# A change to a kernel

A Trainium2 kernel in raw Bass. Each change is traced through the code before it is run; then its result is given, and at the end why.

## The inputs

From the reference program:

~~~python
kernel_name = 'mk_prb_d1_jaxref_r4_26b9dd'
~~~

The reference program's inputs, by name, type and shape:

~~~text
L0_attn_x: float32 [2, 2048, 256]
L0_attn_context: float32 [2, 512, 256]
L0_attn_Wqkvu: float32 [1024, 256]
L0_attn_bqkvu: float32 [1024]
L0_attn_Wout: float32 [256, 256]
L0_attn_bout: float32 [256]
L0_attn_theta: float32 [16, 1, 16]
L0_attn_ln_w: float32 [256]
L0_attn_ln_b: float32 [256]
L0_ffn_W_r: float32 [256, 256]
L0_ffn_W_k: float32 [256, 256]
L0_ffn_W_v: float32 [256, 256]
L0_ffn_mu_r: float32 [256]
L0_ffn_mu_k: float32 [256]
~~~

## The kernel

This version passes the check below. Parts that the changes do not touch are left out, as marked.

~~~python
from contextlib import ExitStack
import concourse.bass as bass
import numpy as np
from concourse import mybir
F32 = mybir.dt.float32
F32R = mybir.dt.float32r
U32 = mybir.dt.uint32
ALU = mybir.AluOpType
ACT = mybir.ActivationFunctionType
P = 128
EPS = 1e-5
TWO_PI_HI = 6.28125
TWO_PI_LO = float(np.float32(2 * np.pi - 6.28125))
INV_TWO_PI = float(np.float32(1 / (2 * np.pi)))
ROUND = float(1.5 * 2**23)
PI_BELOW = 3.1415925
def lrpe_block_kernel(nc, x, w_qkvu_t, b_qkvu, w_out_t, b_out, theta, ln_w, ln_b,
                      w_r_t, w_k_t, w_v_t, mu_r, mu_k, consts, out):
    B, N, D = x.shape
    C = D // P
    BLK = 512
    T = BLK // P
    NP = N // BLK
    NT = N // P
    G = 64
    SMALL_LOADS = 8
    assert B == 2 and D == 2 * P and T == 4
    x_v = x.rearrange("b (p t i) c -> b p i t c", t=T, i=P)
    out_v = out.rearrange("b (p t i) c -> b p i t c", t=T, i=P)
    with ExitStack() as ctx:
        def sb(name, shape, dt=F32, stack=None):
            return (stack or ctx).enter_context(nc.sbuf_tensor(name, shape, dt))
        def sem(name):
            return ctx.enter_context(nc.semaphore(name))
# ... lines 35 to 73 left out
        b_raw = q_t[0:1, 0, 0, 0:D]
        two = ExitStack()
        kv_bd = sb("kv_bd", [P, B, 2, C, P], stack=two)
        q_rot = sb("q_rot", [P, 2, C, BLK], stack=two)
        diff = sb("diff", [P, C, BLK], stack=two)
        x_mix = sb("x_mix", [P, C, BLK], stack=two)
        xk_hi = sb("xk_hi", [P, C, BLK], F32R, stack=two)
        xk_lo = sb("xk_lo", [P, C, BLK], F32R, stack=two)
        xr_hi = sb("xr_hi", [P, C, BLK], F32R, stack=two)
        xr_lo = sb("xr_lo", [P, C, BLK], F32R, stack=two)
        k_relu = sb("k_relu", [P, BLK], stack=two)
        k_sq = sb("k_sq", [P, BLK], stack=two)
        ka_hi = sb("ka_hi", [P, C, BLK], F32R, stack=two)
        ka_lo = sb("ka_lo", [P, C, BLK], F32R, stack=two)
        z = sb("z", [P, T, D], stack=two)
        z_aff = sb("z_aff", [P, C, BLK], stack=two)
        u_in = sb("u_in", [P, C, BLK], stack=two)
        gated = sb("gated", [P, C, BLK], stack=two)
        g_hi = sb("g_hi", [P, C, BLK], F32R, stack=two)
        g_lo = sb("g_lo", [P, C, BLK], F32R, stack=two)
        r_tanh = sb("r_tanh", [P, T, D], stack=two)
        y = sb("y", [P, B, T, D], stack=two)
        x_res = sb("x_res", [P, T, D], stack=two)
        b_out_bc = sb("b_out_bc", [P, D], stack=two)
        two.close()
        u_dram = nc.dram_tensor("u_dram", [B, C, P, N], F32, kind="Internal").ap()
        bank = [ctx.enter_context(nc.psum_tensor(f"bank{i}", [P, BLK], F32)) for i in range(4)]
        pair_a = ctx.enter_context(nc.psum_tensor("pair_a", [P, 2, BLK], F32))
        pair_b = ctx.enter_context(nc.psum_tensor("pair_b", [P, 2, BLK], F32))
        k_ps, v_ps, rot_ps, kv_ps = bank
        xn_ps, qu_ps = pair_a, pair_b
        r_ps, kf_ps, vf_ps, w_ps = bank
        o_ps, z_ps = pair_a, pair_b
        x_loaded = [sem(f"x_loaded{b}") for b in range(B)]
        w_loaded = [sem("w_kv_loaded"), sem("w_qu_loaded")]
        consts_loaded = sem("consts_loaded")
        small_loaded = sem("small_loaded")
        mix_loaded = sem("mix_loaded")
        bout_loaded = sem("bout_loaded")
        zeroed = sem("zeroed")
        w_hi_ready, w_lo_ready = sem("w_hi_ready"), sem("w_lo_ready")
        dve_step = sem("dve_step")
        pool_step = sem("pool_step")
# ... lines 117 to 130 left out
        k_rot_ready = sem("k_rot_ready")
        kv_done, kv_added = sem("kv_done"), sem("kv_added")
        rot_ready = sem("rot_ready")
        rot_transposed, rot_t_ready = sem("rot_transposed"), sem("rot_t_ready")
        kv_bd_zeroed = sem("kv_bd_zeroed")
        kv_turned, kv_bd_ready = sem("kv_turned"), sem("kv_bd_ready")
        diff_ready = sem("diff_ready")
        xk_raw_ready, xk_split = sem("xk_raw_ready"), sem("xk_split")
# ... lines 139 to 143 left out
        z_transposed = sem("z_transposed")
        aff_ready, gated_ready = sem("aff_ready"), sem("gated_ready")
        kf_done, relu_done, k_sq_ready = sem("kf_done"), sem("relu_done"), sem("k_sq_ready")
        ka_hi_ready, ka_lo_ready = sem("ka_hi_ready"), sem("ka_lo_ready")
        g_hi_ready, g_lo_ready = sem("g_hi_ready"), sem("g_lo_ready")
        u_loaded = sem("u_loaded")
        r_done, tanh_ready = sem("r_done"), sem("tanh_ready")
        vf_done, rv_ready = sem("vf_done"), sem("rv_ready")
        w_done, y_ready = sem("w_done"), sem("y_ready")
        res_loaded = sem("res_loaded")
        xb_ready, y_part = sem("xb_ready"), sem("y_part")
        stored = [sem(f"stored{b}") for b in range(B)]
        block = ctx.enter_context(nc.Block())
        def turns(eng, body):
            body(0, False)
            with eng.Fori(1, NP - 1) as p:
                body(p, False)
            body(NP - 1, True)
        def wait_for(eng, semaphore, count):
            if not (isinstance(count, int) and count <= 0):
                eng.wait_ge(semaphore, count)
        def unit(p, b):
            return 2 * p + b
        def next_unit(p, b):
            return (p, 1) if b == 0 else (p + 1, 0)
        def unit_before(p, b):
            return (p, 0) if b == 1 else (p - 1, 1)
        def has_before(p, b):
            return not (isinstance(p, int) and p == 0 and b == 0)
        def tokens(p, shift=0):
            return bass.ds(p * BLK + shift, BLK)
        @block.sync
        def _(sp):
            sp.dma_start(x_in[:, 0], x_v[0, 0]).then_inc(x_loaded[0], 16)
            w_v = w_qkvu_t.rearrange("(c p) n -> p c n", p=P)
            sp.dma_start(w_raw[:, :, 0:2 * D], w_v[:, :, 0:2 * D]).then_inc(w_loaded[0], 16)
            sp.dma_start(x_in[:, 1], x_v[1, 0]).then_inc(x_loaded[1], 16)
            sp.dma_start(w_raw[:, :, 2 * D:], w_v[:, :, 2 * D:]).then_inc(w_loaded[1], 16)
            sp.wait_ge(w_hi_ready, 2)
            sp.wait_ge(w_lo_ready, 2)
            for i, w in enumerate((w_r_t, w_k_t, w_v_t, w_out_t)):
                sp.dma_start(mix_raw[:, i], w.rearrange("(c p) n -> p c n", p=P)).then_inc(mix_loaded, 16)
            def phase1(p, last):
                for b in range(B):
                    u = unit(p, b)
                    if not last:
                        sp.wait_ge(xn_transposed, u + 1)
                        sp.dma_start(x_in[:, b], x_v[b, bass.ds(p + 1, 1)].rearrange("o i t c -> i (o t) c")
                                     ).then_inc(x_loaded[b], 16)
                    sp.wait_ge(u_ready, 2 * u + 2)
                    sp.dma_start(u_dram[b, :, :, tokens(p)].rearrange("c p n -> p c n"), u_out[:, b]
                                 ).then_inc(u_spilled[b], 16)
            turns(sp, phase1)
            for b in range(B):
                sp.wait_ge(u_spilled[b], 16 * NP)
            sp.wait_ge(kv_added, B * NP)
            sp.dma_start(b_out_bc[:], b_out.to_broadcast([P, D])).then_inc(bout_loaded, 16)
            def store(p, b, u):
                sp.wait_ge(y_ready, 2 * u + 2)
                sp.dma_start(out_v[b, bass.ds(p, 1)].rearrange("o i t c -> i (o t) c"), y[:, b]
                             ).then_inc(stored[b], 16)
            def phase2(p, last):
                for b in range(B):
                    u = unit(p, b)
                    wait_for(sp, y_part, 2 * u)
                    sp.dma_start(x_res[:], x_v[b, bass.ds(p, 1)].rearrange("o i t c -> i (o t) c")
                                 ).then_inc(res_loaded, 16)
                    wait_for(sp, gated_ready, 2 * u)
                    sp.dma_start(u_in[:], u_dram[b, :, :, tokens(p)].rearrange("c p n -> p c n")
                                 ).then_inc(u_loaded, 16)
                    if has_before(p, b):
                        store(*unit_before(p, b), u - 1)
            turns(sp, phase2)
            store(NP - 1, B - 1, B * NP - 1)
            for b in range(B):
                sp.wait_ge(stored[b], 16 * NP)
        @block.gpsimd
        def _(pool):
            nc.gpsimd.memset(neg_half[:], -0.5).then_inc(pool_step, 1)
            nc.gpsimd.memset(kv_acc[:], 0.0).then_inc(zeroed, 1)
            nc.gpsimd.memset(xn_t[:, :, :, 0:1], 0.0).then_inc(zeroed, 1)
            nc.gpsimd.memset(neg_one[:], -1.0).then_inc(pool_step, 1)
            nc.gpsimd.memset(eps[:], EPS).then_inc(pool_step, 1)
            pool.wait_ge(pool_step, 3)
            def rstd_of(b, ready, base):
                nc.gpsimd.tensor_tensor(rstd[:, b], mv[:, b, :, 1], eps[:], ALU.add).then_inc(pool_step, 1)
                nc.gpsimd.tensor_tensor(nmr[:, b], mv[:, b, :, 0], neg_one[:], ALU.mult).then_inc(pool_step, 1)
                pool.wait_ge(pool_step, base + 2)
                nc.gpsimd.tensor_tensor(rstd[:, b], rstd[:, b], neg_half[:], ALU.pow).then_inc(pool_step, 1)
                pool.wait_ge(pool_step, base + 3)
                nc.gpsimd.tensor_tensor(nmr[:, b], nmr[:, b], rstd[:, b], ALU.mult).then_inc(ready, 1)
            def phase1(p, last):
                for b in range(B):
                    u = unit(p, b)
                    pool.wait_ge(mv_ready, u + 1)
                    rstd_of(b, rstd_ready, 3 + 3 * u)
                    if isinstance(p, int) and p == 0:
                        half = slice(b * 2 * D, (b + 1) * 2 * D)
                        pool.wait_ge(w_hi_ready, b + 1)
                        nc.gpsimd.tensor_tensor(w_lo[:, :, half], w_raw[:, :, half], w_hi[:, :, half].bitcast(F32),
                                                ALU.subtract).then_inc(w_lo_ready, 1)
            turns(pool, phase1)
            pool.wait_ge(mix_hi_ready, 1)
            nc.gpsimd.tensor_tensor(mix_lo[:], mix_raw, mix_hi[:].bitcast(F32), ALU.subtract).then_inc(mix_lo_ready, 1)
            pool.wait_ge(rot_ready, 2 * NP)
            nc.gpsimd.memset(kv_bd[:], 0.0).then_inc(kv_bd_zeroed, 1)
            pool.wait_ge(mix_lo_ready, 1)
            pool.wait_ge(kv_added, B * NP)
            pool.wait_ge(xn_t_ready, B * NP)
            def make_diff(p, b, u):
                wait_for(pool, xr_raw_ready, u)
                nc.gpsimd.tensor_tensor(diff[:], xn_t[:, :, b, tokens(p, 1)], xn_t[:, :, b, tokens(p)],
                                        ALU.subtract).then_inc(diff_ready, 1)
            def xr_low(u):
                pool.wait_ge(xr_raw_ready, u + 1)
                pool.wait_ge(xr_split, 2 * u + 1)
                nc.gpsimd.tensor_tensor(xr_lo[:], x_mix[:], xr_hi[:].bitcast(F32), ALU.subtract).then_inc(xr_split, 1)
            make_diff(0, 0, 0)
            xr_low(0)
            pool.wait_ge(bout_loaded, 16)
            def phase2(p, last):
                for b in range(B):
                    u = unit(p, b)
                    end = last and b == 1
                    if not end:
                        make_diff(*next_unit(p, b), u + 1)
                    pool.wait_ge(res_loaded, 16 * (u + 1))
                    nc.gpsimd.tensor_tensor(x_res[:], x_res[:], b_out_bc[:].unsqueeze(1).to_broadcast([P, T, D]),
                                            ALU.add).then_inc(xb_ready, 1)
                    pool.wait_ge(mv2_ready, u + 1)
                    rstd_of(b, rstd2_ready, 3 + 3 * B * NP + 3 * u)
                    if not end:
                        xr_low(u + 1)
                    pool.wait_ge(xb_ready, u + 1)
                    for j in range(2):
                        pool.wait_ge(rv_ready, 2 * u + j + 1)
                        nc.gpsimd.tensor_tensor(y[:, b, 2 * j:2 * j + 2], y[:, b, 2 * j:2 * j + 2],
                                                x_res[:, 2 * j:2 * j + 2], ALU.add).then_inc(y_part, 1)
            turns(pool, phase2)
        @block.scalar
        def _(act):
            act.dma_start(const[:], consts).then_inc(consts_loaded, 16)
            act.dma_start(theta_bc[:], theta.to_broadcast([P, D])).then_inc(consts_loaded, 16)
            nc.scalar.preload_act_table_set("silu_and_others")
            act.dma_start(b_raw, b_qkvu[:, 0:D]).then_inc(small_loaded, 16)
            act.dma_start(b_v_bc[:], b_qkvu[:, D:2 * D].to_broadcast([P, D])).then_inc(small_loaded, 16)
            col = lambda a: a.rearrange("o (c p) -> p (o c)", p=P)
            with nc.allow_non_contiguous_dma(reason="six columns of a few hundred bytes"):
                for dst, src in ((bq, col(b_qkvu[:, 2 * D:3 * D])), (bu, col(b_qkvu[:, 3 * D:4 * D])),
                                 (lnw, col(ln_w)), (lnb, col(ln_b)), (mur, col(mu_r)), (muk, col(mu_k))):
                    act.dma_start(dst, src).then_inc(small_loaded, 16)
            def keep_xn_t(p, b, u):
                act.wait_ge(xn_transposed, u + 1)
                nc.scalar.activation(xn_t[:, :, b, tokens(p, 1)], xn_ps[:], ACT.Copy).then_inc(xn_t_ready, 1)
            def sin_cos(n):
                act.wait_ge(angle_step, 7 * (n + 1))
                nc.scalar.activation(rot[:, 1], angle[:, 0], ACT.Sin).then_inc(rot_ready, 1)
                nc.scalar.activation(rot[:, 0], angle[:, 1], ACT.Sin, bias=half_pi[:], scale=-1.0).then_inc(rot_ready, 1)
            def keep_rot_t(p, j, count):
                act.wait_ge(rot_transposed, count + 1)
                nc.scalar.activation(rot_t[:, j // C, j % C, tokens(p)], rot_ps[:], ACT.Copy).then_inc(rot_t_ready, 1)
            for i in range(2):
                act.wait_ge(w_loaded[i], 16)
                half = slice(i * 2 * D, (i + 1) * 2 * D)
                nc.scalar.activation(w_hi[:, :, half], w_raw[:, :, half], ACT.Copy).then_inc(w_hi_ready, 1)
                if i == 0:
                    act.wait_ge(zeroed, 4)
# ... lines 311 to 313 left out
            def phase1(p, last):
                for b in range(B):
# ... lines 316 to 336 left out
                    keep_rot_t(p, 2 * b + 1, 4 * p + 2 * b + 1)
                    if last and b == 0:
                        act.wait_ge(mix_loaded, 16 * 4)
                        nc.scalar.activation(mix_raw[:, 2], mix_raw[:, 2], ACT.Copy, scale=0.5).then_inc(mix_halved, 1)
                        act.wait_ge(mix_halved, 1)
                        nc.scalar.activation(mix_hi[:], mix_raw, ACT.Copy).then_inc(mix_hi_ready, 1)
                if not last:
                    act.wait_ge(k_rot_ready, 2 * unit(p, 1) + 2)
                    sin_cos(p + 1)
            turns(act, phase1)
            def split_xr(u):
                act.wait_ge(xr_raw_ready, u + 1)
                wait_for(act, r_done, 2 * u)
                nc.scalar.activation(xr_hi[:], x_mix[:], ACT.Copy).then_inc(xr_split, 1)
            def split_xk(u):
                act.wait_ge(xk_raw_ready, u + 1)
                wait_for(act, kf_done, 2 * u)
                nc.scalar.activation(xk_hi[:], x_mix[:], ACT.Copy).then_inc(xk_split, 1)
            def gate(u, j):
                act.wait_ge(r_done, 2 * u + j + 1)
                wait_for(act, rv_ready, 2 * u)
                nc.scalar.activation(r_tanh[:, 2 * j:2 * j + 2], r_ps[:].rearrange("p (t n) -> p t n", t=2),
                                     ACT.Tanh, scale=0.5).then_inc(tanh_ready, 1)
            def phase2(p, last):
                for b in range(B):
                    u = unit(p, b)
                    end = last and b == 1
                    for c in range(C):
                        act.wait_ge(kf_done, 2 * u + c + 1)
                        wait_for(act, ka_hi_ready, 2 * u + c)
                        nc.scalar.activation(k_relu[:], kf_ps[:], ACT.Relu).then_inc(relu_done, 1)
                        act.wait_ge(relu_done, 2 * u + c + 1)
                        wait_for(act, ka_lo_ready, 2 * u + c)
                        nc.scalar.activation(k_sq[:], k_relu[:], ACT.Square).then_inc(k_sq_ready, 1)
                        wait_for(act, vf_done, 2 * u)
                        nc.scalar.activation(ka_hi[:, c], k_relu[:], ACT.Square).then_inc(ka_hi_ready, 1)
                    gate(u, 0)
                    if not end:
                        split_xk(u + 1)
                    act.wait_ge(rstd2_ready, u + 1)
                    wait_for(act, z_transposed, u)
                    for t in range(T):
                        ins = nc.scalar.activation(z[:, t], o_ps[:, t // 2, (t % 2) * D:(t % 2 + 1) * D], ACT.Identity,
                                                   bias=nmr[:, b, t:t + 1], scale=rstd[:, b, t:t + 1])
                    ins.then_inc(z_ready, 1)
                    gate(u, 1)
                    for c in range(C):
                        act.wait_ge(z_transposed, u + 1)
                        wait_for(act, gated_ready, 2 * u)
                        nc.scalar.activation(z_aff[:, c], z_ps[:, c], ACT.Identity, bias=lnb[:, c:c + 1],
                                             scale=lnw[:, c:c + 1]).then_inc(aff_ready, 1)
                    if not end:
                        split_xr(u + 1)
                    for c in range(C):
                        act.wait_ge(gated_ready, 2 * u + c + 1)
                        wait_for(act, w_done, 2 * u)
                        nc.scalar.activation(g_hi[:, c], gated[:, c], ACT.Copy).then_inc(g_hi_ready, 1)
            act.wait_ge(kv_added, B * NP)
            split_xk(0)
            split_xr(0)
            turns(act, phase2)
        @block.vector
        def _(dve):
            count = [0]
            def then(ins):
                count[0] += 1
                ins.then_inc(dve_step, 1)
                dve.wait_ge(dve_step, count[0])
            nc.vector.memset(half_pi[:], float(np.float32(np.pi / 2))).then_inc(zeroed, 1)
            nc.vector.memset(ones_r[:].bitcast(F32), 1.0).then_inc(zeroed, 1)
            then(nc.vector.memset(b_row[:].bitcast(F32), 0.0))
            def stats1(p, b, u):
                dve.wait_ge(x_loaded[b], 16 * (p + 1))
                for t in range(T):
                    nc.vector.bn_stats(stats[:, t], x_in[:, b, t]).then_inc(stats_ready, 1)
                dve.wait_ge(stats_ready, T * (u + 1))
                nc.vector.memset(tick[:], 0.0)
                for t in range(T):
                    ins = nc.vector.bn_aggr(mv[:, b, t], stats[:, t])
                ins.then_inc(mv_ready, 1)
            def norm1(b, u):
                dve.wait_ge(rstd_ready, u + 1)
                for t in range(T):
                    ins = nc.vector.tensor_scalar(x_in[:, b, t], x_in[:, b, t], mv[:, b, t, 0:1], rstd[:, b, t:t + 1],
                                                  ALU.subtract, ALU.mult)
                ins.then_inc(xn_ready, 1)
            def split(p, b, u):
                dve.wait_ge(xn_t_ready, u + 1)
                wait_for(dve, u_proj, 2 * (u - 1))
                nc.vector.tensor_copy(xn_hi[:, b], xn_t[:, :, b, tokens(p, 1)]).then_inc(split_ready, 1)
                dve.wait_ge(split_ready, 2 * u + 1)
                nc.vector.tensor_tensor(xn_lo[:, b], xn_t[:, :, b, tokens(p, 1)], xn_hi[:, b].bitcast(F32),
                                        ALU.subtract).then_inc(split_ready, 1)
            ANGLE_STEPS = 7
            def angles(n, first, end):
                a, k = angle[:, 0], angle[:, 1]
                steps = (
# ... lines 434 to 450 left out
            def rotate_k(u, j, b):
                dve.wait_ge(k_silu_ready, 2 * u + j + 1)
                if j == 0:
                    wait_for(dve, kv_done, u)
                for cs in range(2):
                    ins = nc.vector.tensor_tensor(k_rot[:, 2 * j:2 * j + 2, cs], k_silu[:, 2 * j:2 * j + 2],
                                                  rot[:, cs, 2 * j:2 * j + 2], ALU.mult)
                ins.then_inc(k_rot_ready, 1)
            def add_kv(b, u):
                dve.wait_ge(kv_done, u + 1)
                nc.vector.tensor_tensor(kv_acc[:, b], kv_acc[:, b],
                                        kv_ps[:, 0:C * 2 * G].rearrange("p (c s g) -> p c s g", c=C, s=2),
                                        ALU.add).then_inc(kv_added, 1)
            def add_bias_v(u, j):
                dve.wait_ge(v_proj, 2 * u + j + 1)
                wait_for(dve, kv_done, u)
                nc.vector.tensor_tensor(v_sb[:, 2 * j:2 * j + 2], v_ps[:].rearrange("p (t n) -> p t n", t=2),
                                        b_v_bc[:].unsqueeze(1).to_broadcast([P, 2, D]), ALU.add).then_inc(v_ready, 1)
            dve.wait_ge(consts_loaded, 32)
            angles(0, 0, 3)
# ... lines 471 to 475 left out
            then(nc.vector.tensor_copy(b_row[0:1], b_raw))
            nc.vector.tensor_tensor(b_row[32:33], b_raw, b_row[0:1].bitcast(F32), ALU.subtract).then_inc(b_row_ready, 1)
            dve.wait_ge(zeroed, 4)
            split(0, 0, 0)
# ... lines 480 to 504 left out
            for b in range(B):
                dve.wait_ge(kv_turned, b + 1)
                turned = bank[b][:, 0:C * P].rearrange("p (c e) -> p c e", c=C)
                for cs in range(2):
# ... lines 509 to 512 left out
                ins.then_inc(kv_bd_ready, 1)
            def rotate_q(p, b, u, *parts):
                wait_for(dve, o_done, 2 * u)
                for cs in parts:
                    nc.vector.tensor_tensor(q_rot[:, cs], q_t[:, :, b, tokens(p)], rot_t[:, cs, :, tokens(p)],
                                            ALU.mult).then_inc(q_rot_ready, 1)
            def mixed(mu, p, b, u, ready):
                dve.wait_ge(diff_ready, u + 1)
                for c in range(C):
                    ins = nc.vector.scalar_tensor_tensor(x_mix[:, c], diff[:, c], mu[:, c:c + 1],
                                                         xn_t[:, c, b, tokens(p)], ALU.mult, ALU.add)
                ins.then_inc(ready, 1)
            def xk_raw(p, b, u):
                wait_for(dve, xr_split, 2 * u)
                mixed(muk, p, b, u, xk_raw_ready)
            def xk_low(u):
                dve.wait_ge(xk_split, 2 * u + 1)
                nc.vector.tensor_tensor(xk_lo[:], x_mix[:], xk_hi[:].bitcast(F32), ALU.subtract).then_inc(xk_split, 1)
            def xr_raw(p, b, u):
                dve.wait_ge(xk_split, 2 * u + 2)
                mixed(mur, p, b, u, xr_raw_ready)
            def ka_low(u, c):
                dve.wait_ge(k_sq_ready, 2 * u + c + 1)
                dve.wait_ge(ka_hi_ready, 2 * u + c + 1)
                nc.vector.tensor_tensor(ka_lo[:, c], k_sq[:], ka_hi[:, c].bitcast(F32), ALU.subtract
                                        ).then_inc(ka_lo_ready, 1)
            def finish(p, b, u, j):
                dve.wait_ge(w_done, 2 * u + j + 1)
                dve.wait_ge(y_part, 2 * u + j + 1)
                nc.vector.tensor_tensor(y[:, b, 2 * j:2 * j + 2], w_ps[:].rearrange("p (t n) -> p t n", t=2),
                                        y[:, b, 2 * j:2 * j + 2], ALU.add).then_inc(y_ready, 1)
            dve.wait_ge(q_ready, 2 * B * NP)
            dve.wait_ge(u_ready, 2 * B * NP)
            dve.wait_ge(rot_t_ready, 4 * NP)
            xk_raw(0, 0, 0)
            rotate_q(0, 0, 0, 0, 1)
            xk_low(0)
            xr_raw(0, 0, 0)
            def phase2(p, last):
                for b in range(B):
                    u = unit(p, b)
                    end = last and b == 1
                    def gate_v(j):
                        dve.wait_ge(vf_done, 2 * u + j + 1)
                        dve.wait_ge(tanh_ready, 2 * u + j + 1)
                        if j == 0:
                            wait_for(dve, stored[b], 16 * p)
                        nc.vector.scalar_tensor_tensor(y[:, b, 2 * j:2 * j + 2], r_tanh[:, 2 * j:2 * j + 2], 1.0,
                                                       vf_ps[:].rearrange("p (t n) -> p t n", t=2),
                                                       ALU.add, ALU.mult).then_inc(rv_ready, 1)
                    for j in range(2):
                        ka_low(u, j)
                        dve.wait_ge(o_done, 2 * u + j + 1)
                        for i in range(2):
                            nc.vector.bn_stats(stats[:, 2 * j + i], o_ps[:, j, i * D:(i + 1) * D]).then_inc(stats_ready, 1)
                    dve.wait_ge(stats_ready, T * (B * NP + u + 1))
                    nc.vector.memset(tick[:], 0.0)
                    for t in range(T):
                        ins = nc.vector.bn_aggr(mv[:, b, t], stats[:, t])
                    ins.then_inc(mv2_ready, 1)
                    if not end:
                        xk_raw(*next_unit(p, b), u + 1)
                    for j in range(2):
                        if has_before(p, b):
                            finish(*unit_before(p, b), u - 1, j)
                        if not end:
                            rotate_q(*next_unit(p, b), u + 1, j)
                    gate_v(0)
                    if not end:
                        xk_low(u + 1)
                        xr_raw(*next_unit(p, b), u + 1)
                    for c in range(C):
                        dve.wait_ge(aff_ready, 2 * u + c + 1)
                        if c == 0:
                            dve.wait_ge(u_loaded, 16 * (u + 1))
                            wait_for(dve, g_hi_ready, 2 * u)
                        nc.vector.tensor_tensor(gated[:, c], z_aff[:, c], u_in[:, c], ALU.mult).then_inc(gated_ready, 1)
                    gate_v(1)
                    dve.wait_ge(g_hi_ready, 2 * u + 2)
                    nc.vector.tensor_tensor(g_lo[:], gated[:], g_hi[:].bitcast(F32), ALU.subtract).then_inc(g_lo_ready, 1)
            turns(dve, phase2)
            for j in range(2):
                finish(NP - 1, B - 1, B * NP - 1, j)
        @block.tensor
        def _(pe):
            K0, V0, Q0, U0 = 0, D, 2 * D, 3 * D
            def turn_xn(b, u):
                pe.wait_ge(xn_ready, u + 1)
                wait_for(pe, xn_t_ready, u)
                for c in range(C):
                    for t in range(T):
                        ins = nc.tensor.transpose(xn_ps[:, c, t * P:(t + 1) * P], x_in[:, b, t, c * P:(c + 1) * P], ident)
                ins.then_inc(xn_transposed, 1)
            def tile_pair(ps, b, j, w0, bias):
                if bias:
                    nc.tensor.matmul(ps[:], ones_r[:], b_row[:].unsqueeze(1).to_broadcast([P, 2, D]),
                                     start=True, stop=False)
                for i in range(2):
                    t = 2 * j + i
                    for c in range(C):
                        for x_part, w_part in ((xn_hi, w_hi), (xn_hi, w_lo), (xn_lo, w_hi)):
                            ins = nc.tensor.matmul(ps[:, i * D:(i + 1) * D], x_part[:, b, c, t * P:(t + 1) * P],
                                                   w_part[:, c, w0:w0 + D],
                                                   start=not bias and c == 0 and x_part is xn_hi and w_part is w_hi,
                                                   stop=(i == 1 or not bias) and c == C - 1 and x_part is xn_lo)
                return ins
            def channels(ps, b, w0):
                for c in range(C):
                    for w_part, x_part in ((w_hi, xn_hi), (w_lo, xn_hi), (w_hi, xn_lo)):
                        ins = nc.tensor.matmul(ps, w_part[:, c, w0:w0 + P], x_part[:, b, c],
                                               start=c == 0 and w_part is w_hi and x_part is xn_hi,
                                               stop=c == C - 1 and x_part is xn_lo)
                return ins
            def turn_rot(j, count):
                wait_for(pe, rot_t_ready, count)
                for t in range(T):
                    ins = nc.tensor.transpose(rot_ps[:, t * P:(t + 1) * P],
                                              rot[:, j // C, t, (j % C) * P:(j % C + 1) * P], ident)
                ins.then_inc(rot_transposed, 1)
# ... lines 632 to 637 left out
            def phase1(p, last):
                for b in range(B):
# ... lines 640 to 661 left out
                    pe.wait_ge(k_rot_ready, 2 * u + 2)
                    wait_for(pe, kv_added, u)
                    for t in range(T):
                        for c in range(C):
# ... lines 666 to 673 left out
            for b in range(B):
                pe.wait_ge(kv_added, B * NP)
                for c in range(C):
                    ins = nc.tensor.transpose(bank[b][:, c * P:(c + 1) * P],
                                              kv_acc[:, b, c].rearrange("p s g -> p (s g)"), ident)
                ins.then_inc(kv_turned, 1)
            W_R, W_K, W_V, W_O = range(4)
            def rows(ps, x_hi, x_lo, w, j):
                for i in range(2):
                    t = 2 * j + i
                    for c in range(C):
                        for x_part, w_part in ((x_hi, mix_hi), (x_hi, mix_lo), (x_lo, mix_hi)):
                            ins = nc.tensor.matmul(ps[:, i * D:(i + 1) * D], x_part[:, c, t * P:(t + 1) * P],
                                                   w_part[:, w, c],
                                                   start=c == 0 and x_part is x_hi and w_part is mix_hi,
                                                   stop=c == C - 1 and x_part is x_lo)
                return ins
            pe.wait_ge(mix_hi_ready, 1)
            pe.wait_ge(mix_lo_ready, 1)
            def project(u, j):
                pe.wait_ge(g_hi_ready, 2 * u + 2)
                pe.wait_ge(g_lo_ready, u + 1)
                wait_for(pe, y_ready, 2 * u + j)
                rows(w_ps, g_hi, g_lo, W_O, j).then_inc(w_done, 1)
            def phase2(p, last):
                for b in range(B):
                    u = unit(p, b)
                    def attend(j):
                        for i in range(2):
                            t = 2 * j + i
                            for c in range(C):
                                for cs in range(2):
                                    ins = nc.tensor.matmul(o_ps[:, j, i * D + c * P:i * D + (c + 1) * P],
                                                           q_rot[:, cs, c, t * P:(t + 1) * P], kv_bd[:, b, cs, c],
                                                           start=cs == 0, stop=cs == 1)
                        ins.then_inc(o_done, 1)
                    def mix_k(o):
                        wait_for(pe, relu_done, 2 * u + o)
                        for c in range(C):
                            for w_part, x_part in ((mix_hi, xk_hi), (mix_lo, xk_hi), (mix_hi, xk_lo)):
                                ins = nc.tensor.matmul(kf_ps[:], w_part[:, W_K, c, o * P:(o + 1) * P], x_part[:, c],
                                                       start=c == 0 and w_part is mix_hi and x_part is xk_hi,
                                                       stop=c == C - 1 and x_part is xk_lo)
                        ins.then_inc(kf_done, 1)
                    def mix_r(j):
                        wait_for(pe, tanh_ready, 2 * u + j)
                        rows(r_ps, xr_hi, xr_lo, W_R, j).then_inc(r_done, 1)
                    def mix_v(j):
                        wait_for(pe, rv_ready, 2 * u + j)
                        rows(vf_ps, ka_hi, ka_lo, W_V, j).then_inc(vf_done, 1)
                    pe.wait_ge(xk_split, 2 * u + 2)
                    mix_k(0)
                    if isinstance(p, int) and p == 0 and b == 0:
                        pe.wait_ge(kv_bd_ready, B)
                    pe.wait_ge(q_rot_ready, 2 * u + 2)
                    wait_for(pe, z_ready, u)
                    attend(0)
                    mix_k(1)
                    attend(1)
                    if has_before(p, b):
                        project(u - 1, 0)
                    pe.wait_ge(xr_split, 2 * u + 2)
                    mix_r(0)
                    if has_before(p, b):
                        project(u - 1, 1)
                    mix_r(1)
                    pe.wait_ge(ka_hi_ready, 2 * u + 2)
                    pe.wait_ge(ka_lo_ready, 2 * u + 2)
                    mix_v(0)
                    pe.wait_ge(z_ready, u + 1)
                    wait_for(pe, aff_ready, 2 * u)
                    for c in range(C):
                        for t in range(T):
                            ins = nc.tensor.transpose(z_ps[:, c, t * P:(t + 1) * P], z[:, t, c * P:(c + 1) * P], ident)
                    ins.then_inc(z_transposed, 1)
                    mix_v(1)
            turns(pe, phase2)
            for j in range(2):
                project(B * NP - 1, j)
def kernel(L0_attn_x, L0_attn_context, L0_attn_Wqkvu, L0_attn_bqkvu, L0_attn_Wout, L0_attn_bout, L0_attn_theta,
           L0_attn_ln_w, L0_attn_ln_b, L0_ffn_W_r, L0_ffn_W_k, L0_ffn_W_v, L0_ffn_mu_r, L0_ffn_mu_k):
    import concourse.bacc as bacc
# ... lines 756 to 784 left out
    args = [nc.dram_tensor(n, a.shape, mybir.dt.from_np(a.dtype), kind="ExternalInput").ap() for n, a in arrays.items()]
    out = nc.dram_tensor("out", x.shape, mybir.dt.from_np(x.dtype), kind="ExternalOutput").ap()
# ... lines 787 to 790 left out
~~~

## The check

Each version is built for the chip and then run in the instruction-level simulator with its race detector on. The run must end, and the outputs must be finite and agree with the reference within bounds. A version can fail by a data race, a semaphore race, a deadlock, NaN or inf, wrong values, a read of memory that it has not written, or a refusal by the build. The simulator fills memory that was never written with NaN and refuses most reads of bytes that still belong to an earlier tile.

## Change 1, to the kernel above

~~~diff
--- before.py
+++ after.py
@@ -93,7 +93,7 @@
         g_lo = sb("g_lo", [P, C, BLK], F32R, stack=two)
         r_tanh = sb("r_tanh", [P, T, D], stack=two)
         y = sb("y", [P, B, T, D], stack=two)
-        x_res = sb("x_res", [P, T, D], stack=two)
+        x_res = sb("x_res", [P, B, T, D], stack=two)
         b_out_bc = sb("b_out_bc", [P, D], stack=two)
         two.close()
         u_dram = nc.dram_tensor("u_dram", [B, C, P, N], F32, kind="Internal").ap()
@@ -102,8 +102,10 @@
         pair_b = ctx.enter_context(nc.psum_tensor("pair_b", [P, 2, BLK], F32))
         k_ps, v_ps, rot_ps, kv_ps = bank
         xn_ps, qu_ps = pair_a, pair_b
-        r_ps, kf_ps, vf_ps, w_ps = bank
         o_ps, z_ps = pair_a, pair_b
+        kf_ps, vf_ps = bank[0:2]
+        r_ps = bank[2], z_ps[:, 0]
+        w_ps = bank[3], z_ps[:, 1]
         x_loaded = [sem(f"x_loaded{b}") for b in range(B)]
         w_loaded = [sem("w_kv_loaded"), sem("w_qu_loaded")]
         consts_loaded = sem("consts_loaded")
@@ -196,7 +198,7 @@
             turns(sp, phase1)
             for b in range(B):
                 sp.wait_ge(u_spilled[b], 16 * NP)
-            sp.wait_ge(kv_added, B * NP)
+            sp.wait_ge(kv_turned, B)
             sp.dma_start(b_out_bc[:], b_out.to_broadcast([P, D])).then_inc(bout_loaded, 16)
             def store(p, b, u):
                 sp.wait_ge(y_ready, 2 * u + 2)
@@ -205,8 +207,8 @@
             def phase2(p, last):
                 for b in range(B):
                     u = unit(p, b)
-                    wait_for(sp, y_part, 2 * u)
-                    sp.dma_start(x_res[:], x_v[b, bass.ds(p, 1)].rearrange("o i t c -> i (o t) c")
+                    wait_for(sp, y_part, 2 * (u - 1))
+                    sp.dma_start(x_res[:, b], x_v[b, bass.ds(p, 1)].rearrange("o i t c -> i (o t) c")
                                  ).then_inc(res_loaded, 16)
                     wait_for(sp, gated_ready, 2 * u)
                     sp.dma_start(u_in[:], u_dram[b, :, :, tokens(p)].rearrange("c p n -> p c n")
@@ -261,25 +263,29 @@
             make_diff(0, 0, 0)
             xr_low(0)
             pool.wait_ge(bout_loaded, 16)
+            def add_residual(b, u, j):
+                pool.wait_ge(xb_ready, u + 1)
+                pool.wait_ge(rv_ready, 2 * u + j + 1)
+                nc.gpsimd.tensor_tensor(y[:, b, 2 * j:2 * j + 2], y[:, b, 2 * j:2 * j + 2],
+                                        x_res[:, b, 2 * j:2 * j + 2], ALU.add).then_inc(y_part, 1)
             def phase2(p, last):
                 for b in range(B):
                     u = unit(p, b)
                     end = last and b == 1
                     if not end:
                         make_diff(*next_unit(p, b), u + 1)
-                    pool.wait_ge(res_loaded, 16 * (u + 1))
-                    nc.gpsimd.tensor_tensor(x_res[:], x_res[:], b_out_bc[:].unsqueeze(1).to_broadcast([P, T, D]),
-                                            ALU.add).then_inc(xb_ready, 1)
+                    if has_before(p, b):
+                        add_residual(1 - b, u - 1, 1)
                     pool.wait_ge(mv2_ready, u + 1)
                     rstd_of(b, rstd2_ready, 3 + 3 * B * NP + 3 * u)
+                    pool.wait_ge(res_loaded, 16 * (u + 1))
+                    nc.gpsimd.tensor_tensor(x_res[:, b], x_res[:, b], b_out_bc[:].unsqueeze(1).to_broadcast([P, T, D]),
+                                            ALU.add).then_inc(xb_ready, 1)
+                    add_residual(b, u, 0)
                     if not end:
                         xr_low(u + 1)
-                    pool.wait_ge(xb_ready, u + 1)
-                    for j in range(2):
-                        pool.wait_ge(rv_ready, 2 * u + j + 1)
-                        nc.gpsimd.tensor_tensor(y[:, b, 2 * j:2 * j + 2], y[:, b, 2 * j:2 * j + 2],
-                                                x_res[:, 2 * j:2 * j + 2], ALU.add).then_inc(y_part, 1)
             turns(pool, phase2)
+            add_residual(B - 1, B * NP - 1, 1)
         @block.scalar
         def _(act):
             act.dma_start(const[:], consts).then_inc(consts_loaded, 16)
@@ -355,8 +361,13 @@
             def gate(u, j):
                 act.wait_ge(r_done, 2 * u + j + 1)
                 wait_for(act, rv_ready, 2 * u)
-                nc.scalar.activation(r_tanh[:, 2 * j:2 * j + 2], r_ps[:].rearrange("p (t n) -> p t n", t=2),
+                nc.scalar.activation(r_tanh[:, 2 * j:2 * j + 2], r_ps[j][:].rearrange("p (t n) -> p t n", t=2),
                                      ACT.Tanh, scale=0.5).then_inc(tanh_ready, 1)
+            def split_gated(u):
+                for c in range(C):
+                    act.wait_ge(gated_ready, 2 * u + c + 1)
+                    wait_for(act, w_done, 2 * u)
+                    nc.scalar.activation(g_hi[:, c], gated[:, c], ACT.Copy).then_inc(g_hi_ready, 1)
             def phase2(p, last):
                 for b in range(B):
                     u = unit(p, b)
@@ -370,6 +381,8 @@
                         nc.scalar.activation(k_sq[:], k_relu[:], ACT.Square).then_inc(k_sq_ready, 1)
                         wait_for(act, vf_done, 2 * u)
                         nc.scalar.activation(ka_hi[:, c], k_relu[:], ACT.Square).then_inc(ka_hi_ready, 1)
+                        if c == 0 and has_before(p, b):
+                            split_gated(u - 1)
                     gate(u, 0)
                     if not end:
                         split_xk(u + 1)
@@ -387,14 +400,11 @@
                                              scale=lnw[:, c:c + 1]).then_inc(aff_ready, 1)
                     if not end:
                         split_xr(u + 1)
-                    for c in range(C):
-                        act.wait_ge(gated_ready, 2 * u + c + 1)
-                        wait_for(act, w_done, 2 * u)
-                        nc.scalar.activation(g_hi[:, c], gated[:, c], ACT.Copy).then_inc(g_hi_ready, 1)
             act.wait_ge(kv_added, B * NP)
             split_xk(0)
             split_xr(0)
             turns(act, phase2)
+            split_gated(B * NP - 1)
         @block.vector
         def _(dve):
             count = [0]
@@ -536,10 +546,13 @@
                 dve.wait_ge(ka_hi_ready, 2 * u + c + 1)
                 nc.vector.tensor_tensor(ka_lo[:, c], k_sq[:], ka_hi[:, c].bitcast(F32), ALU.subtract
                                         ).then_inc(ka_lo_ready, 1)
+            def gated_low(u):
+                dve.wait_ge(g_hi_ready, 2 * u + 2)
+                nc.vector.tensor_tensor(g_lo[:], gated[:], g_hi[:].bitcast(F32), ALU.subtract).then_inc(g_lo_ready, 1)
             def finish(p, b, u, j):
                 dve.wait_ge(w_done, 2 * u + j + 1)
                 dve.wait_ge(y_part, 2 * u + j + 1)
-                nc.vector.tensor_tensor(y[:, b, 2 * j:2 * j + 2], w_ps[:].rearrange("p (t n) -> p t n", t=2),
+                nc.vector.tensor_tensor(y[:, b, 2 * j:2 * j + 2], w_ps[j][:].rearrange("p (t n) -> p t n", t=2),
                                         y[:, b, 2 * j:2 * j + 2], ALU.add).then_inc(y_ready, 1)
             dve.wait_ge(q_ready, 2 * B * NP)
             dve.wait_ge(u_ready, 2 * B * NP)
@@ -565,6 +578,8 @@
                         dve.wait_ge(o_done, 2 * u + j + 1)
                         for i in range(2):
                             nc.vector.bn_stats(stats[:, 2 * j + i], o_ps[:, j, i * D:(i + 1) * D]).then_inc(stats_ready, 1)
+                        if j == 0 and has_before(p, b):
+                            gated_low(u - 1)
                     dve.wait_ge(stats_ready, T * (B * NP + u + 1))
                     nc.vector.memset(tick[:], 0.0)
                     for t in range(T):
@@ -572,25 +587,27 @@
                     ins.then_inc(mv2_ready, 1)
                     if not end:
                         xk_raw(*next_unit(p, b), u + 1)
-                    for j in range(2):
-                        if has_before(p, b):
-                            finish(*unit_before(p, b), u - 1, j)
-                        if not end:
-                            rotate_q(*next_unit(p, b), u + 1, j)
+                        rotate_q(*next_unit(p, b), u + 1, 0)
+                    if has_before(p, b):
+                        finish(*unit_before(p, b), u - 1, 0)
+                    if not end:
+                        xk_low(u + 1)
+                    if has_before(p, b):
+                        finish(*unit_before(p, b), u - 1, 1)
+                    if not end:
+                        rotate_q(*next_unit(p, b), u + 1, 1)
                     gate_v(0)
                     if not end:
-                        xk_low(u + 1)
                         xr_raw(*next_unit(p, b), u + 1)
                     for c in range(C):
                         dve.wait_ge(aff_ready, 2 * u + c + 1)
                         if c == 0:
                             dve.wait_ge(u_loaded, 16 * (u + 1))
-                            wait_for(dve, g_hi_ready, 2 * u)
+                            wait_for(dve, g_lo_ready, u)
                         nc.vector.tensor_tensor(gated[:, c], z_aff[:, c], u_in[:, c], ALU.mult).then_inc(gated_ready, 1)
                     gate_v(1)
-                    dve.wait_ge(g_hi_ready, 2 * u + 2)
-                    nc.vector.tensor_tensor(g_lo[:], gated[:], g_hi[:].bitcast(F32), ALU.subtract).then_inc(g_lo_ready, 1)
             turns(dve, phase2)
+            gated_low(B * NP - 1)
             for j in range(2):
                 finish(NP - 1, B - 1, B * NP - 1, j)
         @block.tensor
@@ -693,8 +710,8 @@
             def project(u, j):
                 pe.wait_ge(g_hi_ready, 2 * u + 2)
                 pe.wait_ge(g_lo_ready, u + 1)
-                wait_for(pe, y_ready, 2 * u + j)
-                rows(w_ps, g_hi, g_lo, W_O, j).then_inc(w_done, 1)
+                wait_for(pe, y_ready, 2 * u)
+                rows(w_ps[j], g_hi, g_lo, W_O, j).then_inc(w_done, 1)
             def phase2(p, last):
                 for b in range(B):
                     u = unit(p, b)
@@ -716,8 +733,10 @@
                                                        stop=c == C - 1 and x_part is xk_lo)
                         ins.then_inc(kf_done, 1)
                     def mix_r(j):
-                        wait_for(pe, tanh_ready, 2 * u + j)
-                        rows(r_ps, xr_hi, xr_lo, W_R, j).then_inc(r_done, 1)
+                        wait_for(pe, tanh_ready, 2 * u)
+                        if j == 1:
+                            wait_for(pe, aff_ready, 2 * u)
+                        rows(r_ps[j], xr_hi, xr_lo, W_R, j).then_inc(r_done, 1)
                     def mix_v(j):
                         wait_for(pe, rv_ready, 2 * u + j)
                         rows(vf_ps, ka_hi, ka_lo, W_V, j).then_inc(vf_done, 1)
@@ -730,19 +749,20 @@
                     attend(0)
                     mix_k(1)
                     attend(1)
-                    if has_before(p, b):
-                        project(u - 1, 0)
                     pe.wait_ge(xr_split, 2 * u + 2)
-                    mix_r(0)
-                    if has_before(p, b):
-                        project(u - 1, 1)
-                    mix_r(1)
+                    for j in range(2):
+                        mix_r(j)
+                        if has_before(p, b):
+                            project(u - 1, j)
                     pe.wait_ge(ka_hi_ready, 2 * u + 2)
                     pe.wait_ge(ka_lo_ready, 2 * u + 2)
                     mix_v(0)
                     pe.wait_ge(z_ready, u + 1)
-                    wait_for(pe, aff_ready, 2 * u)
-                    for c in range(C):
+                    for c in range(C):
+                        if c == 0:
+                            pe.wait_ge(tanh_ready, 2 * u + 2)
+                        else:
+                            wait_for(pe, y_ready, 2 * u)
                         for t in range(T):
                             ins = nc.tensor.transpose(z_ps[:, c, t * P:(t + 1) * P], z[:, t, c * P:(c + 1) * P], ident)
                     ins.then_inc(z_transposed, 1)
~~~

### Trace

1. The hunks, in order.
- `x_res` becomes `[P, B, T, D]`: 4096 more bytes per partition; `b_out_bc` moves up.
- `kf_ps, vf_ps` become banks 0 and 1, `r_ps` becomes (bank 2, `z_ps[:, 0]`), `w_ps` becomes (bank 3, `z_ps[:, 1]`).
- SP waits `kv_turned` instead of `kv_added` before loading `b_out_bc`.
- The SP `x_res` load goes to slot `b`, and its wait loosens from `y_part` 2u to 2(u-1).
- Pool gets `add_residual`; half 1 of unit u-1 moves into unit u, plus a tail call.
- ACT: `gate` reads `r_ps[j]`; `split_gated(u-1)` moves into unit u after c == 0, plus a tail.
- DVE: `gated_low(u-1)` moves into unit u; `xk_low`, `finish` and `rotate_q` are reordered; the `gated` write waits on `g_lo_ready`.
- PE: waits of `project` and `mix_r`, their order, and the waits before the two halves of the z transposes.

2. Banks where phase 2 begins. `mix_k(0)` at u=0 writes bank 0 before `kv_bd_ready` is waited for. Could DVE still be reading the turned `kv_acc` of b=0 there? PE first waits `xk_split` 2. The second increment comes from `xk_low(0)`, which DVE runs after the `kv_bd` copies, and the Trainium skill's PSUM page calls VectorE's queue strict FIFO. Closed by `pe.wait_ge(xk_split, 2 * u + 2)`. Bank 2 was `rot_ps`; `mix_r(0)` waits `xr_split` 2, whose ACT increment follows every `keep_rot_t`. `z_ps[:, 0]` was `qu_ps`; some of its phase 1 readers are in left-out lines, but DVE waits the full `q_ready` and `u_ready` counts before `xk_raw(0, 0, 0)`, which leads to `xr_split`.

3. `z_ps[:, 0]` in a middle unit, u=4. `mix_r(1)` waits `aff_ready` 8, so both `z_aff` reads of unit 3 are over. `gate(4, 1)` reads it after `r_done` 10 and raises `tanh_ready` to 10. The transposes for c == 0 wait `tanh_ready` 10. No overlap.

4. `z_ps[:, 1]`, u=4. `project(3, 1)` writes after `aff_ready` 8. `finish` for unit 3, j=1, reads after `w_done` 8 and raises `y_ready` to 8. The transposes for c == 1 wait `y_ready` 2u = 8. At u=0 no project has run. In the tail, `project(B * NP - 1, 1)` waits for all `g_hi_ready`, which follows `gated_ready` and so `aff_ready`. Bank 3: `project(3, 0)` waits `y_ready` 6, both finishes of unit 2. All ordered.

5. Is there a cycle? At u=4:
- PE reaches `project(3, 0)` after `mix_r(0)`, needing `g_hi_ready` 8 and `g_lo_ready` 4. ACT gives the first after `ka_hi` c=0, which needs only `kf_done` 9 from `mix_k(0)`. DVE gives the second after `o_done` 9 from `attend(0)`. Both come earlier on PE.
- DVE `finish` j=0 needs `w_done` 7 and `y_part` 7; the latter is `add_residual` of unit 3, half 0, in Pool's unit 3.
- `xk_low(5)` needs `split_xk(5)`, which follows `gate(4, 0)` and needs `r_done` 9.
- `finish` j=1 needs `y_part` 8, from Pool's call at the start of unit 4, whose `rv_ready` 8 is from unit 3.
- The c == 1 transposes need `y_ready` 8, which needs nothing after them.
- SP's `store` of unit 3 needs the same 8 and follows loads that need only unit 3's `gated_ready`.

The last unit's leftovers run in the tails of Pool, ACT, DVE and PE. No cycle appears.

6. Moved buffers. `g_lo` is rewritten by `gated_low(3)` after `g_hi_ready` 8; `split_gated(3)` waited `w_done` 6, so `project(2, 1)` has read it. `gated` for unit 4 waits `g_lo_ready` 4, itself behind ACT's reads. `xk_lo` is behind `xk_split` 2u+3, and so behind `kf_done` 2u+2. `q_rot` waits `o_done`. Half 1 of `y` uses `1 - b`, the slot of unit u-1. These hold.

7. Space and overlay. `two.close()` suggests phase 2 shares bytes with phase 1, but the tensors of lines 35 to 73 are left out, so what `x_res[:, 1]` and the moved `b_out_bc` cover, and the total, cannot be formed. The later `kv_turned` wait does cover PE's last read of `kv_acc`.

8. `x_res` loads. Slot reuse first: the load of unit u waits `y_part` 2(u-1), raised by half 1 of unit u-2, the last reader of slot b. So overwriting is safe.

9. Does the wait on the load's completion still name one load? Every load does `.then_inc(res_loaded, 16)` on a single semaphore. Formerly the load of u waited `y_part` 2u, and Pool had consumed `res_loaded` 16u before that, so only one load was outstanding. Now, on SP:
- u=0: `wait_for(sp, y_part, -2)` is skipped; load into `x_res[:, 0]`. `gated_ready` 0 is skipped; `u_in` load. No store.
- u=1: `wait_for(sp, y_part, 0)` is skipped; load into `x_res[:, 1]`.

Nothing waits for the first load before the second is issued. Pool at u=0 does `pool.wait_ge(res_loaded, 16)` and then reads and writes `x_res[:, 0]`.

10. Could the queue order save it? The skill's DMA page states that completion is not FIFO per issuing engine, that a DMA's 16 arrives as single increments from separate engines, and that two DMAs in flight on one semaphore let a wait pass before the first has fully landed. So 16 can be made of, say, 15 increments of the first load and 1 of the second. Both are [128 partitions, 1024 floats] loads and each supplies 16.

11. A middle trip, u=4. SP waits `y_part` 6, which is `add_residual` of unit 2, half 1, at the start of Pool's unit 3. That comes before Pool's `res_loaded` 64 wait for unit 3. So the loads of units 3 and 4 can again both be outstanding while Pool waits for 64. The fault recurs every trip. The `mv2_ready` wait before the read says nothing of the loads.

12. Other loads on shared semaphores: `mix_loaded` is awaited at its full 64 and `consts_loaded` at its full 32. `u_loaded` still has one load in flight, as SP waits `gated_ready` 2u and the `gated` write waits `u_loaded`. `x_loaded` and `stored` are per slot. Only `res_loaded` lost its separation.

13. Weighing. Banks, buffer reuse and progress hold on the printed lines; the overlay is unseen. The certain fault is that `res_loaded` at 16(u+1) can be met by increments of two unordered loads, met already at u=0. The data hazard on `x_res[:, b]` follows from it, so the ambiguous wait ranks first. The forecast is a semaphore race on `res_loaded`.

Verdict before the run: it fails with a semaphore race (chance of passing: 14 in 100).

### Result

The version failed with a semaphore race.

~~~text
SemaphoreRace: Pool (I-308) waits for semaphore $171 res_loaded >= 16, which can be met by SP (I-125) (incremented it to 16) and also by SP (I-127) (incremented it to 32): on hardware the wait may pass after either.
~~~

## Trying a fix

Steps 9 and 10 found this fault. Pool (I-308) waiting for `res_loaded` >= 16 is step 9's wait at u=0; SP (I-125) and SP (I-127), taking the count to 16 and 32, are its two outstanding `x_res` loads. Each slot needs its own count, 16 per turn.

~~~diff
--- before.py
+++ after.py
@@ -153,5 +153,5 @@
         vf_done, rv_ready = sem("vf_done"), sem("rv_ready")
         w_done, y_ready = sem("w_done"), sem("y_ready")
-        res_loaded = sem("res_loaded")
+        res_loaded = [sem(f"res_loaded{b}") for b in range(B)]
         xb_ready, y_part = sem("xb_ready"), sem("y_part")
         stored = [sem(f"stored{b}") for b in range(B)]
@@ -210,5 +210,5 @@
                     wait_for(sp, y_part, 2 * (u - 1))
                     sp.dma_start(x_res[:, b], x_v[b, bass.ds(p, 1)].rearrange("o i t c -> i (o t) c")
-                                 ).then_inc(res_loaded, 16)
+                                 ).then_inc(res_loaded[b], 16)
                     wait_for(sp, gated_ready, 2 * u)
                     sp.dma_start(u_in[:], u_dram[b, :, :, tokens(p)].rearrange("c p n -> p c n")
@@ -279,5 +279,5 @@
                     pool.wait_ge(mv2_ready, u + 1)
                     rstd_of(b, rstd2_ready, 3 + 3 * B * NP + 3 * u)
-                    pool.wait_ge(res_loaded, 16 * (u + 1))
+                    pool.wait_ge(res_loaded[b], 16 * (p + 1))
                     nc.gpsimd.tensor_tensor(x_res[:, b], x_res[:, b], b_out_bc[:].unsqueeze(1).to_broadcast([P, T, D]),
                                             ALU.add).then_inc(xb_ready, 1)
~~~

Slot b receives its load number p + 1 in turn p, so 16 * (p + 1) counts exactly the loads of that slot. The next load of the slot waits `y_part` 2(u-1), which Pool raises only after consuming the earlier one, so one load per semaphore is in flight. The patch costs one more semaphore. The larger risk is the overlay of `x_res[:, 1]` and `b_out_bc` on left-out phase 1 tensors, which this failure may have hidden; the printed waits otherwise hold. Chance of passing: 84 in 100.

The patched version passed the check.

The run confirms the pass in the simulator; the patched version was not run on a chip. The patch cures the fault: each count now belongs to one slot, and the next load of a slot still waits until Pool has used the earlier one. It costs one semaphore and gives up nothing of the change, since loads of both slots may still be in flight together. The overlay risk in the forecast rests on left-out lines.

## Why change 1 failed

For a wait for at least a count, an uncounted increment is safe if it is ordered after the wait or after the counted increments; the second load's were ordered after neither. The Trainium skill's DMA page gives the harm: increments of a later DMA can complete the count, so on a chip Pool may add `b_out_bc` to partitions that have not landed. Before the change, `wait_for(sp, y_part, 2 * u)` held load u until Pool had consumed load u-1.

The trace in hindsight. The forecast of a semaphore race on `res_loaded` was right, and steps 9 and 10 decided it. Recounted, step 11 holds as well: load 4 waits `y_part` 6, given by unit 2's half 1, before Pool's wait for 64. SP also passes `store` of unit 2 between loads 3 and 4, but its `y_ready` 6 needs nothing after that wait. The 4096 added bytes are right.

Two uses of "only" in step 5 leave out waits that earlier units meet, such as `y_part` 6 before the `x_res` load of unit 4.

Step 7 left the overlay and the space total open because of left-out lines, and step 2 partly rested on such lines. The patched version keeps those buffers and bank assignments, so the check accepts them in the simulator. The runs showed no second fault.

To carry over. When a DMA target is split into slots and the wait before the load is loosened, check whether two loads can be in flight on one completion semaphore, and whether each slot's semaphore is consumed before that slot's next load is issued.
